# A change to a kernel

A Trainium2 kernel in raw Bass. Each change is traced through the code before it is run; then its result is given, and at the end why.

## The inputs

The reference program's inputs, by name, type and shape:

~~~text
x: float32 [16, 100, 256]
ctx_768: float32 [16, 361, 192]
mask_BxS2_bk0: bool [16, 361]
g_xattn: float32 [4]
g_ffn: float32 [4]
L0_xattn_ln_x_g: float32 [192]
L0_xattn_ln_x_b: float32 [192]
L0_xattn_ln_l_g: float32 [256]
L0_xattn_ln_l_b: float32 [256]
L0_xattn_qn_g: float32 [64]
L0_xattn_kn_g: float32 [64]
L0_xattn_Wq: float32 [256, 256]
L0_xattn_Wkv: float32 [512, 192]
L0_xattn_Wlkv: float32 [512, 256]
L0_xattn_Wo: float32 [256, 256]
L0_xattn_bo: float32 [256]
L0_ffn_router_w: float32 [256, 8]
L0_ffn_router_b: float32 [8]
L0_ffn_w1: float32 [8, 256, 2048]
L0_ffn_b1: float32 [8, 2048]
L0_ffn_w2: float32 [8, 1024, 256]
L0_ffn_b2: float32 [8, 256]
L1_xattn_Wq: float32 [256, 512]
L1_xattn_Wk: float32 [192, 512]
L1_xattn_Wv: float32 [192, 512]
L1_xattn_Wo: float32 [512, 256]
L1_xattn_bo: float32 [256]
L1_ffn_Ws1: float32 [256, 128]
L1_ffn_Ws2: float32 [128, 256]
L1_ffn_W1: float32 [8, 256, 128]
L1_ffn_W2: float32 [8, 128, 256]
L1_ffn_Wr: float32 [256, 8]
L2_xattn_Wq: float32 [256, 256]
L2_xattn_Wk: float32 [256, 192]
L2_xattn_Wv: float32 [256, 192]
L2_xattn_Wo: float32 [256, 256]
L2_xattn_bo: float32 [256]
L2_ffn_gate_w: float32 [8, 256]
L2_ffn_weight: float32 [8, 256, 256]
L3_xattn_ln1_g: float32 [256]
L3_xattn_ln1_b: float32 [256]
L3_xattn_ln2_g: float32 [192]
L3_xattn_ln2_b: float32 [192]
L3_xattn_Wq: float32 [256, 256]
L3_xattn_bq: float32 [256]
L3_xattn_Wk: float32 [192, 256]
L3_xattn_bk: float32 [256]
L3_xattn_Wv: float32 [192, 256]
L3_xattn_bv: float32 [256]
L3_xattn_Wo: float32 [256, 256]
L3_xattn_bo: float32 [256]
L3_ffn_slot_init: float32 [64, 256]
L3_ffn_w1: float32 [512, 128]
L3_ffn_b1: float32 [128]
L3_ffn_w2: float32 [128, 64]
L3_ffn_b2: float32 [64]
L3_ffn_tau: float32 [1]
L3_ffn_Wih: float32 [768, 256]
L3_ffn_Whh: float32 [768, 256]
L3_ffn_bih: float32 [768]
L3_ffn_bhh: float32 [768]
L3_ffn_wq: float32 [256, 64]
L3_ffn_bq: float32 [64]
L3_ffn_wk: float32 [256, 64]
L3_ffn_bk: float32 [64]
L3_ffn_wv: float32 [256, 256]
L3_ffn_bv: float32 [256]
L3_ffn_ln_g: float32 [256]
L3_ffn_ln_b: float32 [256]
L3_ffn_wvp: float32 [256, 256]
L3_ffn_bvp: float32 [256]
L3_ffn_wo: float32 [256, 256]
L3_ffn_bo: float32 [256]
~~~

## The kernel

This version passes the check below. Parts that the changes do not touch are left out, as marked.

~~~python
from contextlib import ExitStack
import concourse.bass as bass
from concourse import mybir
ALU = mybir.AluOpType
ACT = mybir.ActivationFunctionType
F32 = mybir.dt.float32
U8 = mybir.dt.uint8
U32 = mybir.dt.uint32
I32 = mybir.dt.int32
AXX = mybir.AxisListType.X
B, T, D = 16, 100, 256
NC, DC = 361, 192
P = 128
# ... lines 14 to 18 left out
LN_EPS = 1e-5
# ... lines 20 to 24 left out
PAIRS = (2, 4, 2, 0)
# ... lines 26 to 32 left out
STEPS = tuple(len(e) + sum(len(g) for g in gs) for e, gs in zip(EARLY, GROUPS))
NORMS = (2, 1, 1, 2)
MAXES = (2, 1, 1, 1)
E0, HID0 = 8, 1024
TILES0 = (B * T - E0) // P + E0
# ... lines 38 to 43 left out
ALONE = tuple(n for n in AHEAD if n < 8)
BY_STEP = {5: 0, 6: 1, 3: 4, 4: 3, 7: 2}
# ... lines 46 to 52 stand in the diff
SLOT_ROUNDS = B // (2 * SLOTS_AT_ONCE)
PICKED = 2 * B // SLOT_ROUNDS + 3
NTOK = B * T
TILES = -(-NTOK // P)
GROUP = 4 * T
# ... lines 58 to 78 left out
        self.sem, self.before = sem, before
# ... lines 80 to 87 left out
    counts.update(ctx_in0=16 * B, ctx_in1=16 * B, mask_in0=8 * B * (L == 0), mask_in1=8 * B * (L == 0), cleared=1)
# ... lines 89 to 105 left out
def wait_for(eng, signal, count):
    if isinstance(count, int) and count <= 0:
        return
    eng.wait_ge(signal.sem, signal.before + count)
def apart(eng):
    eng.nop(nofuse=True)
def wait_count(eng, sem, count):
    if isinstance(count, int) and count <= 0:
        return
    eng.wait_ge(sem, count)
def pipelined(eng, prepare, attend, finish, n=B):
    prepare(0, 0)
    attend(0, 0, True)
    attend(1, 1, True)
    with eng.Fori(1, n // 2 - 1) as i:
        attend(2 * i, 0, True)
        attend(2 * i + 1, 1, True)
    attend(n - 2, 0, True)
    attend(n - 1, 1, False)
    finish(n - 1, 1)
# ... lines 126 to 134 left out
def in_turn(eng, one, n=B):
    one(0, 0)
    one(1, 1)
    with eng.Fori(1, n // 2) as i:
        one(2 * i, 0)
        one(2 * i + 1, 1)
def flamingo_kernel(nc, a, out):
    ctx = ExitStack()
    with ctx:
        def sb(name, shape, dt=F32):
            return ctx.enter_context(nc.sbuf_tensor(name, shape, dt))
        def ps(name, shape):
            return ctx.enter_context(nc.psum_tensor(name, shape, F32))
        X = sb("X", [P, B, D])
        ident = sb("ident", [P, P])
        gates = sb("gates", [P, 8])
        x_st6 = sb("x_st6", [P, B, 6])
        neg_half = sb("neg_half", [P, 32])
        work = sb("work", [P, WORK])
        bank = [ps(f"bank{i}", [P, 512]) for i in range(8)]
# ... lines 155 to 157 left out
            def take(self, *shape, dt=F32):
                n = 1
                for s in shape:
                    n *= s
                words = n if dt in (F32, U32, I32) else (n + 3) // 4
                v = work[:, self.at:self.at + words]
                self.at += words
                assert self.at <= WORK, self.at
                if dt != F32:
                    v = v.bitcast(dt)[:, 0:n]
                names = " ".join("abcd"[:len(shape)])
                sizes = {"abcd"[i]: s for i, s in enumerate(shape)}
                return v.rearrange(f"p ({names}) -> p {names}", **sizes)
        loads = []
# ... lines 172 to 219 left out
        ew0 = resident(1, "F0_router_w", 2)
        eb0 = row(1, "F0_router_b")
# ... lines 222 to 229 left out
        loaded = [ctx.enter_context(nc.semaphore(f"weights_loaded_{p}")) for p in range(8)]
        n_loads = [0] * 8
# ... lines 232 to 236 left out
        at = []
        for L in range(4):
            before = {n: sum(raised_by_attention(k)[n] for k in range(L)) for n in raised_by_attention(0)}
            at.append(Named(**{n: Signal(sem, before[n]) for n, sem in shared.by_name.items()}))
        mx0 = signals(nc, ctx, "routed", "ln_x rstd_x x_turned x_copied logits route "
# ... lines 242 to 251 left out
        area = Area()
# ... lines 253 to 257 left out
        XN = [area.take(D) for _ in range(2)]
# ... lines 259 to 264 left out
        OT = area.take(4, T)
# ... lines 266 to 279 left out
        KT, V = zip(*[(area.take(2048), area.take(2048)) for _ in range(2)])
# ... lines 281 to 287 left out
        R_bank = bank[5]
        J_bank = (bank[6], bank[7])
        area = Area()
        Fmv, Frs = area.take(B, 2), area.take(B)
        normed = area.at
        FX = [area.take(D) for _ in range(2)]
        FXT = [area.take(2, T) for _ in range(2)]
        LG = [area.take(8) for _ in range(2)]
        V8 = [area.take(8) for _ in range(2)]
        I8 = [area.take(8, dt=U32) for _ in range(2)]
# ... lines 298 to 301 left out
        mixture = area.at
        TXI = area.take(TILES0, dt=I32)
# ... lines 304 to 311 stand in the diff
        NT = [area.take(E0) for _ in range(4)]
        TE = area.take(TILES0, E0)
# ... lines 314 to 316 left out
        area.at = ct_end
# ... lines 318 to 326 left out
        area.at = kv_at
        W1 = [area.take(2, 2 * HID0) for _ in range(2)]
# ... lines 329 to 334 stand in the diff
        GLG, GV8, GI8 = area.take(TILES, 8), area.take(TILES, 8), area.take(TILES, 8, dt=U32)
# ... lines 336 to 340 left out
        area.at = mixture
# ... lines 342 to 350 left out
        area.at = pairs_at
        def pair_buffers(k):
            w = Named(AL=area.take(2, NS), ALP=ALP[k], ALT=area.take(T), AS=area.take(2), AR=area.take(2), DEN=area.take(1),
                      AX=area.take(1), AU=area.take(1), AI=area.take(1), y6=area.take(6), ymv=area.take(2), yrs=area.take(1))
            at, more = area.at, w.by_name
# ... lines 356 to 386 left out
        for dst, n in ((SI, "slot_init2"), (Sb1, "b1"), (Sbq, "bq"), (Sbk, "bk"), (Sg, "ln_g"), (Sb, "ln_b"), (BD, "apart"),
                       (SW2, "w2")):
            slot_loads.append((dst, a["F3_" + n]))
        for dst, n in ((SIT, "slot_initT2"), (SW1, "w1"), (SWih, "WihT"), (SWhh, "WhhT"), (SWq, "wq"), (SWk, "wk"),
                       (SWv, "wv"), (SWvp, "wvp"), (SWo, "wo")):
            slot_loads.append((dst, a["F3_" + n].rearrange("(c p) n -> p c n", p=P)))
        for dst, n in ((Sbih, "bih"), (Sbhh, "bhh"), (Sb2, "b2"), (Sbv, "bv"), (Sbvp, "bvp"), (Sbo, "bo"), (TAU[:, 0:1], "tau")):
# ... lines 394 to 403 left out
        def begin(eng, p):
            if p > 0:
                eng.wait_ge(ended, 4 * p)
# ... lines 407 to 412 left out
        def _(sp):
            sp.dma_start(gates[:, :], a["gates"].rearrange("(o n) -> o n", o=1).broadcast_to([P, 8])).then_inc(start.gates, 16)
            sp.dma_start(ident[:, :], a["ident"]).then_inc(start.consts, 16)
            def first_loads():
                sp.dma_start(X[0:T, :, :], a["x"].rearrange("b t d -> t b d")).then_inc(start.x_loaded, 16)
                for q, dst, src in loads:
                    if q == 0:
                        sp.dma_start(dst, src, allow_slow_non_contiguous=True).then_inc(loaded[q], 16)
            def later_loads():
                sp.wait_ge(start.zeros, 2)
# ... lines 423 to 429 stand in the diff
                    sp.dma_start(dst, src).then_inc(mx3.w_in, 16)
            def store(i, j):
                s = mx0
                sp.wait_ge(s.y_copied, i + 1)
                apart(sp)
                sp.dma_start(sorted_y[bass.ds(i * P, P), :], YR[j][:, :]
# ... lines 436 to 439 left out
            def attention(L):
# ... lines 441 to 445 left out
                def load(t, j):
# ... lines 447 to 462 left out
                    else:
                        wait_for(sp, s.proj, STEPS[L] * (t - 1))
                        apart(sp)
# ... lines 466 to 472 left out
                if L == 1:
# ... lines 474 to 479 stand in the diff
                    load(2 * i, 0)
# ... lines 481 to 483 left out
            def routed_experts():
                begin(sp, 1)
                s = mx0
                sp.wait_ge(s.places, PLACED)
                def rows(i, j):
                    sp.dma_start(TR[j][:, :], sorted_x[bass.ds(i * P, P), :]).then_inc((s.rows_in0, s.rows_in1)[j], 16)
# ... lines 490 to 541 left out
            begin(sp, PHASES)
            for p in range(PHASES):
                if n_loads[p]:
                    sp.wait_ge(loaded[p], 16 * n_loads[p])
            sp.dma_start(out.rearrange("b t d -> t b d"), X[0:T, :, :]).then_inc(stored, 16)
            sp.wait_ge(stored, 16)
        @block.gpsimd
        def _(pool):
            nc.gpsimd.memset(zeros[:, :], 0.0).then_inc(start.zeros, 1)
# ... lines 551 to 556 stand in the diff
                                                 bass.IndirectOffsetOnAxis(PI[0:T, t:t + 1], 0)
                                                 ).then_inc((mx0.gathered0, mx0.gathered1, mx0.gathered2, mx0.gathered3)[group], 16)
            def attention(L):
                s = at[L]
                if L != 1:
                    begin(pool, 2 * L)
                def norms(t, j):
                    if L in (0, 3):
                        wait_for(pool, s.ln_ctx, 10 * t + 7)
# ... lines 566 to 571 stand in the diff
                def rms(t, j):
                    for n, step in enumerate(RMS_STEPS):
                        k = BY_STEP[step]
                        wait_for(pool, s.qk_rms, 10 * t + 2 * n + 2)
                        nc.gpsimd.tensor_tensor(rr[j][:, 4 * k:4 * k + 4], rr[j][:, 4 * k:4 * k + 4], neg_half[:, 0:4],
                                                ALU.pow).then_inc(s.rqk.sem, 1)
                        v = QK[j][:, k, :].rearrange("p (h w) -> p h w", w=HWID[0])
                        r = rr[j][:, 4 * k:4 * k + 4].rearrange("p (n o) -> p n o", o=1).broadcast_to([P, 4, HWID[0]])
                        wait_for(pool, s.rqk, 5 * t + n + 1)
                        nc.gpsimd.tensor_tensor(v, v, r, ALU.mult).then_inc(s.qk_scaled.sem, 1)
# ... lines 582 to 587 stand in the diff
                    rows_back(0)
                    rows_back(1)
# ... lines 590 to 604 left out
            def rstd_x(s, p, last=True):
                begin(pool, p)
                pool.wait_ge(s.ln_x, B + 1)
                nc.gpsimd.tensor_tensor(Frs[0:T, :], Frs[0:T, :], neg_half[0:T, 0:B], ALU.pow).then_inc(s.rstd_x, 1)
                if last:
# ... lines 610 to 616 stand in the diff
                    nc.gpsimd.indirect_dma_start(sorted_x, bass.IndirectOffsetOnAxis(PI[0:T, t:t + 1], 0), XR0[0:T, t, :],
                                                 None).then_inc(s.scattered, 16)
# ... lines 619 to 622 left out
            def add_rows(s):
                for b in range(B):
                    for i in range(b * T // P, ((b + 1) * T - 1) // P + 1):
                        pool.wait_ge((s.moved0, s.moved1)[i % 2], moved_by(i))
                    nc.gpsimd.tensor_tensor(X[0:T, b, :], X[0:T, b, :], YB[0:T, b, :], ALU.add).then_inc(s.resid, 1)
# ... lines 628 to 634 left out
            def slot_mixer():
# ... lines 636 to 638 left out
                pool.wait_ge(s.ln_x, 2 * B + 1)
# ... lines 640 to 656 left out
        def _(act):
            act.wait_ge(start.gates, 16)
            nc.scalar.activation(gates[:, :], gates[:, :], ACT.Tanh).then_inc(start.gates_done, 1)
            act.wait_ge(loaded[0], 16 * n_loads[0])
            nc.scalar.mul(qg0s[:, :], q_gain[:, :], HWID[0] ** -0.5).then_inc(start.scaled, 1)
            act.wait_ge(start.scaled, 1)
            def attention(L):
# ... lines 664 to 741 left out
                def o_copy(t, j):
                    wait_for(act, s.o_turned, t + 1)
                    wait_for(act, s.out, t)
                    if L == 3:
                        for c in range(2):
                            m = CW[c]
# ... lines 748 to 753 stand in the diff
                                       ).then_inc(s.o_copied.sem, 1)
                def v_copy(t, j):
                    wait_for(act, s.valued, t + 1)
                    for m in range(2):
                        ins = nc.scalar.activation(OT[:, 2 + m, :], R_bank[:, m * T:(m + 1) * T], ACT.Identity,
                                                   bias=bv3[:, m:m + 1])
                    ins.then_inc(s.v_copied.sem, 1)
                def prepare(t, j):
                    for n in steps_of(L, t):
                        step(t, j, n)
                def attend(t, j, more):
                    started = not (isinstance(t, int) and t == 0)
                    if L == 3:
                        if started:
                            o_copy(t - 1, 1 - j)
                        if more:
                            step(t + 1, 1 - j, 0)
                        exp(t, j, 0)
                        if started:
                            v_copy(t - 1, 1 - j)
                    else:
                        exp(t, j, 0)
                        exp(t, j, 1)
                        if started:
                            o_copy(t - 1, 1 - j)
                    for n in EARLY[L]:
                        if more and not (L == 3 and n == 0):
                            step(t + 1, 1 - j, n)
                    if PAIRS[L] == 0:
                        for h in range(H):
                            for n in GROUPS[L][h]:
                                if more:
                                    step(t + 1, 1 - j, n)
                            if h + 2 < H:
                                exp(t, j, h + 2)
                    for p in range(PAIRS[L]):
                        if p + 1 < PAIRS[L]:
                            exp(t, j, 2 * p + 2)
                            exp(t, j, 2 * p + 3)
                        for n in GROUPS[L][p]:
                            if more:
                                step(t + 1, 1 - j, n)
# ... lines 796 to 821 left out
                        step(1 if n < 8 else 0, 1 if n < 8 else 0, n)
                    three_deep(act, first_attend, finish)
# ... lines 824 to 833 stand in the diff
                               bank[u % 2][:, 0:4 * T].rearrange("p (m c t) -> p m c t", m=2, c=2)).then_inc(s.x_copied, 1)
            def exp_difference(s, n, lo, hi):
                act.wait_ge(s.route, n)
# ... lines 837 to 845 stand in the diff
                                   ).then_inc(s.rows_copied, 1)
                def tile(i, j, more):
                    for f in range(HID0 // P):
# ... lines 849 to 853 left out
                        if f == 4 and more:
# ... lines 855 to 972 left out
        def _(dve):
# ... lines 974 to 979 stand in the diff
                nc.vector.scalar_tensor_tensor(X[0:T, lo:hi, :], XR0[0:T, lo:hi, :], gates[0:T, 4:5], X[0:T, lo:hi, :],
                                               ALU.mult, ALU.add).then_inc(mx0.resid, 1)
                dve.wait_ge(mx0.resid, group + 1)
            def attention(L):
                s = at[L]
                H, W, NK, CH = HEADS[L], HWID[L], KEYS[L], CHUNKS[L]
                if L != 1:
                    begin(dve, 2 * L)
# ... lines 988 to 1006 left out
                if L > 0:
                    dve.wait_ge(loaded[2 * L], 16 * n_loads[2 * L])
                def ln_ctx_stats(t, j):
                    wait_for(dve, (s.ctx_in0, s.ctx_in1)[j], 32 * (t // 2 + 1))
                    b = 10 * t
                    for c in range(NCH):
                        nc.vector.bn_stats(st6[j][:, c, :], C[j][:, c, :]).then_inc(s.ln_ctx.sem, 1)
                    wait_for(dve, s.ln_ctx, b + 3)
                    apart(dve)
                    for c in range(NCH):
                        nc.vector.bn_aggr(mv[j][:, c, :], st6[j][:, c, :]).then_inc(s.ln_ctx.sem, 1)
                    wait_for(dve, s.ln_ctx, b + 6)
                    nc.vector.tensor_scalar(rs[j][:, 0:3], mv[j][:, 0:3, 1], LN_EPS, None, ALU.add).then_inc(s.ln_ctx.sem, 1)
                def ln_ctx_norm(t, j):
                    wait_for(dve, s.rstd_ctx, t + 1)
                    for c in range(NCH):
                        nc.vector.tensor_scalar(CNorm[j][:, c, :], C[j][:, c, :], mv[j][:, c, 0:1], rs[j][:, c:c + 1],
                                                ALU.subtract, ALU.mult).then_inc(s.ln_ctx.sem, 1)
                def ln_x(t, j, k):
                    b = 4 * (NORMS[L] * t + k)
                    src = X[0:T, bass.ds(t, 1), :] if k == 0 else XN[j][0:T, :]
                    if L == 0 and k == 0 and isinstance(t, int) and t == 0:
                        x_in()
                        dve.wait_ge(loaded[0], 16 * n_loads[0])
# ... lines 1031 to 1038 left out
                def ln_x_norm(t, j, k):
                    src = X[0:T, bass.ds(t, 1), :] if k == 0 else XN[j][0:T, :]
                    dst = XN[j] if k == 0 else XN2[j]
                    wait_for(dve, s.rstd_x, NORMS[L] * t + k + 1)
                    nc.vector.tensor_scalar(dst[0:T, :], src, mv[j][0:T, 3, 0:1], rs[j][0:T, 3:4],
                                            ALU.subtract, ALU.mult).then_inc(s.ln_x.sem, 1)
# ... lines 1045 to 1059 left out
                def maximum(t, j, h):
# ... lines 1061 to 1063 left out
                    if L == 0:
# ... lines 1065 to 1072 left out
                        nc.vector.tensor_scalar(nmax[k][0:T, :], pmax[k][0:T, :], -1.0, None, ALU.mult).then_inc(s.maxed.sem, 1)
# ... lines 1074 to 1083 left out
                def o_scale(t, j):
# ... lines 1085 to 1088 left out
                    if H == 1:
                        nc.vector.tensor_scalar(O[0:T, 0:DC], O_bank[0:T, 0:DC], rinv[0:T, 0:1], None, ALU.mult
                                                ).then_inc(s.o_scaled.sem, 1)
                    else:
                        nc.vector.tensor_tensor(O[0:T, 0:H * W].rearrange("p (h w) -> p h w", h=H),
                                                O_bank[0:T, 0:H * W].rearrange("p (h w) -> p h w", h=H),
# ... lines 1095 to 1109 stand in the diff
                    ln_x(t, j, 0)
                    if L == 0 or (L == 3 and isinstance(t, int) and t == 0):
                        ln_ctx_norm(t, j)
                    ln_x_norm(t, j, 0)
                    if NORMS[L] == 2:
                        ln_x(t, j, 1)
                        ln_x_norm(t, j, 1)
                def prepare(t, j):
                    if L == 1:
                        add_back(0)
                    norms(0, 0)
                    norms(1, 1)
                    if L == 1:
                        add_back(1)
                def attend(t, j, more):
                    two_more = two_follow(t, more)
                    back = L == 1 and isinstance(t, int) and t == 0
                    maximum(t, j, 0)
                    if H > 1:
                        maximum(t, j, 1)
                    if L == 3 and more:
                        wait_for(dve, s.pv, t)
                        ln_ctx_norm(t + 1, 1 - j)
                    if two_more:
                        norms(t + 2, j)
                    started = not (isinstance(t, int) and t == 0)
                    if PAIRS[L] == 0:
                        for h in range(H):
                            probs_copy(t, j, h)
                            if h + 2 < H:
                                maximum(t, j, h + 2)
                            if h == 0 and started:
                                residual(t - 1, 1 - j)
                    for p in range(PAIRS[L]):
                        probs_copy(t, j, 2 * p)
                        probs_copy(t, j, 2 * p + 1)
                        if p + 1 < PAIRS[L]:
                            maximum(t, j, 2 * p + 2)
                            maximum(t, j, 2 * p + 3)
                        if p == 0 and started:
                            residual(t - 1, 1 - j)
                        if p in (1, 2) and back:
                            add_back(p + 1)
                    o_scale(t, j)
                def first_attend(t, q):
# ... lines 1155 to 1166 left out
                    if not (isinstance(t, int) and t == 0):
                        residual(t - 1, 1 - j)
                    if follows(t, 3):
                        ln_x_norm(t + 3, 1 - j, 0)
                        ln_x(t + 3, 1 - j, 1)
                    if follows(t, 2):
                        rms(t + 2, j, 0)
                        rms(t + 2, j, 1)
# ... lines 1175 to 1182 stand in the diff
                        mask_row(t + 2, j)
                        rms(t + 2, j, 4)
                    o_scale(t, j)
                if L == 0:
# ... lines 1187 to 1191 left out
                        rms(0, 0, n)
                    wait_for(dve, s.proj, order_of(0, 2) + 1)
# ... lines 1194 to 1199 stand in the diff
                end(dve)
            def x_stats(s, L):
                wait_for(dve, at[L].x_stats, B)
                for t in range(B):
                    nc.vector.bn_aggr(Fmv[0:T, t, :], x_st6[0:T, t, :]).then_inc(s.ln_x, 1)
# ... lines 1205 to 1215 stand in the diff
                                        ALU.subtract, ALU.mult).then_inc(s.ln_x, 1)
            def choose(s, n, lo, hi):
                m = hi - lo
                dve.wait_ge(s.logits, hi)
# ... lines 1220 to 1226 left out
                nc.vector.tensor_tensor(GED[:, 0, lo:hi], GV8[:, lo:hi, 1], GV8[:, lo:hi, 0], ALU.subtract).then_inc(s.route, 1)
                for i in range(lo, hi):
                    nc.vector.max_index(GI8[:, i, :], GV8[:, i, :], GLG[:, i, :]).then_inc(s.route, 1)
# ... lines 1230 to 1243 left out
            def weighted(out, w, lo, hi):
                m = hi - lo
                return nc.vector.tensor_tensor(out[:, lo:hi, :], out[:, lo:hi, :],
# ... lines 1247 to 1275 stand in the diff
                                        ALU.is_equal).then_inc(s.route, 1)
                def wide(v, dims):
                    return v.broadcast_to([P, *dims])
                dve.wait_ge(s.ranks, 1)
                dve.wait_ge(s.route, 3 * B + 2)
                nc.vector.tensor_copy(CUM[0][:, :, :], bank[3][:, 0:B * E0].rearrange("p (b e) -> p b e", b=B)
                                      ).then_inc(s.places, 1)
                n = 1
                for k, d in enumerate((1, 2, 4, 8)):
                    src, dst = CUM[k % 2], CUM[1 - k % 2]
                    dve.wait_ge(s.places, n)
                    nc.vector.tensor_copy(dst[:, 0:d, :], src[:, 0:d, :]).then_inc(s.places, 1)
                    nc.vector.tensor_tensor(dst[:, d:B, :], src[:, d:B, :], src[:, 0:B - d, :], ALU.add).then_inc(s.places, 1)
                    n += 2
                dve.wait_ge(s.places, 9)
                nc.vector.tensor_tensor(GT[:, :, :], wide(CUM[0][:, B - 1:B, :].rearrange("p o e -> p e o"), (E0, STEPS0)),
                                        wide(tile_starts[:, :].rearrange("p (o k) -> p o k", o=1), (E0, STEPS0)),
# ... lines 1293 to 1296 left out
                for k, d in enumerate((1, 2, 4)):
                    src, dst = NT[k], NT[k + 1]
                    dve.wait_ge(s.places, n)
                    nc.vector.tensor_copy(dst[:, 0:d], src[:, 0:d]).then_inc(s.places, 1)
                    nc.vector.tensor_tensor(dst[:, d:E0], src[:, d:E0], src[:, 0:E0 - d], ALU.add).then_inc(s.places, 1)
# ... lines 1302 to 1306 left out
                nc.vector.tensor_tensor(NT[1][:, :], NT[3][:, :], NT[0][:, :], ALU.subtract).then_inc(s.places, 1)
                nc.vector.tensor_tensor(CUM[1][:, :, :], CUM[0][:, :, :], bank[3][:, 0:B * E0].rearrange("p (b e) -> p b e", b=B),
                                        ALU.subtract).then_inc(s.places, 1)
                dve.wait_ge(s.places, 20)
                nc.vector.reduce_sum(TX[0][:, :], TE[:, :, :], axis=AXX).then_inc(s.places, 1)
                nc.vector.tensor_scalar(NT[2][:, :], NT[1][:, :], float(P), None, ALU.mult).then_inc(s.places, 1)
                nc.vector.tensor_tensor(PLACE[0:T, :, :], CUM[1][0:T, :, :],
                                        bank[2][0:T, 0:B * E0].rearrange("p (b e) -> p b e", b=B), ALU.add).then_inc(s.places, 1)
                dve.wait_ge(s.places, 23)
                nc.vector.tensor_scalar(TX[1][:, :], TX[0][:, :], float(E0 - 1), None, ALU.min).then_inc(s.places, 1)
# ... lines 1317 to 1321 left out
                nc.vector.tensor_tensor(PLACE[0:T, :, :], PLACE[0:T, :, :], OH[0:T, :, :], ALU.mult).then_inc(s.places, 1)
# ... lines 1323 to 1325 left out
                dve.wait_ge(s.xr_copied, B)
# ... lines 1327 to 1430 left out
            def slot_mixer():
# ... lines 1432 to 1551 left out
                def y_stats(u, k):
# ... lines 1553 to 1555 left out
                    nc.vector.scalar_tensor_tensor(w.Y[:, :], bank[2 * k + 1][:, 0:D], w.AI[:, 0:1], w.S[:, :],
                                                   ALU.mult, ALU.add).then_inc(s.y_stats, 1)
                    dve.wait_ge(s.y_stats, 4 * u + 1)
                    nc.vector.bn_stats(w.y6[:, :], w.Y[:, :]).then_inc(s.y_stats, 1)
                    dve.wait_ge(s.y_stats, 4 * u + 2)
                    apart(dve)
                    nc.vector.bn_aggr(w.ymv[:, :], w.y6[:, :]).then_inc(s.y_stats, 1)
                    dve.wait_ge(s.y_stats, 4 * u + 3)
                    nc.vector.tensor_scalar(w.yrs[:, :], w.ymv[:, 1:2], LN_EPS, None, ALU.add).then_inc(s.y_stats, 1)
# ... lines 1565 to 1573 left out
                def residual(u, k):
                    dve.wait_ge(s.out, u + 1)
                    dve.wait_ge(s.bo_added, u + 1)
                    xt = X[0:T, 2 * u:2 * u + 2, :]
                    nc.vector.scalar_tensor_tensor(xt, bank[2 * k][0:T, :].rearrange("p (m d) -> p m d", m=2), gates[0:T, 7:8], xt,
                                                   ALU.mult, ALU.add).then_inc(s.resid, 1)
# ... lines 1580 to 1595 left out
                else:
                    (routed_experts, squared_experts, linear_experts, slot_mixer)[p // 2]()
# ... lines 1598 to 1603 stand in the diff
                VN = 512 if L == 1 else 256
                MQ = 4 if L == 1 else 2
                if L != 1:
                    begin(pe, 2 * L)
                wait_for(pe, s.cleared, 1)
                pe.wait_ge(loaded[2 * L], 16 * n_loads[2 * L])
                def step(t, q, n):
                    j = q % 2
                    if L == 0:
                        dst = J_bank[parity_of(t, j, n)]
                        wait_for(pe, s.copied, order_of(t, n) - 1)
                    else:
                        place = place_of(L, t, n)
                        dst = J_bank[(j * STEPS[L] + place) % 2]
# ... lines 1618 to 1628 left out
                    def x_turn():
                        wait_for(pe, s.ln_x, 4 * NORMS[L] * (t + 1))
                        src = XN2[j] if NORMS[L] == 2 else XN[j]
                        for c in range(2):
                            ins = tr(dst[:, c * T:(c + 1) * T], src[0:T, c * P:(c + 1) * P], ident[0:T, 0:T])
                        return ins
# ... lines 1635 to 1740 left out
                def o_turn(t, j):
                    wait_for(pe, s.o_scaled, 2 * (t + 1))
                    wait_for(pe, s.resid, 2 * t)
# ... lines 1744 to 1749 stand in the diff
                    for m in range(2):
                        for c in range(2):
                            ins = nc.tensor.matmul(R_bank[:, m * T:(m + 1) * T], wv[3][0:CW[c], c, m * P:(m + 1) * P],
                                                   OT[0:CW[c], c, :], start=(c == 0), stop=(c == 1))
                    ins.then_inc(s.valued.sem, 1)
                def project(t, j):
                    if L == 3:
                        wait_for(pe, s.v_copied, t + 1)
                    else:
                        wait_for(pe, s.o_copied, t + 1)
                    M = H * W // P
# ... lines 1761 to 1766 stand in the diff
                        step(t, j, n)
                def attend(t, j, more):
                    started = not (isinstance(t, int) and t == 0)
                    scores(t, j, 0)
                    if H > 1:
                        scores(t, j, 1)
                    if started:
                        o_turn(t - 1, 1 - j)
                    for n in EARLY[L]:
                        if more:
                            step(t + 1, 1 - j, n)
                        if L == 3 and n == 0 and started:
                            value(t - 1, 1 - j)
                    if L == 3 and started:
                        project(t - 1, 1 - j)
                    if PAIRS[L] == 0:
                        probs_turn(t, j, 0)
                        for h in range(H):
                            if h + 2 < H:
                                scores(t, j, h + 2)
                            if h == 0 and L != 3 and started:
                                project(t - 1, 1 - j)
                            if h + 1 < H:
                                probs_turn(t, j, h + 1)
                            for n in GROUPS[L][h]:
                                if more:
                                    step(t + 1, 1 - j, n)
                            weigh(t, j, h)
                    for p in range(PAIRS[L]):
                        probs_turn(t, j, 2 * p)
                        probs_turn(t, j, 2 * p + 1)
                        if p == 0 and started:
                            project(t - 1, 1 - j)
                        if p + 1 < PAIRS[L]:
                            scores(t, j, 2 * p + 2)
                            scores(t, j, 2 * p + 3)
                        for n in GROUPS[L][p]:
                            if more:
                                step(t + 1, 1 - j, n)
                        weigh(t, j, 2 * p)
                        weigh(t, j, 2 * p + 1)
# ... lines 1808 to 1842 left out
                if L == 0:
                    for n in ALONE:
# ... lines 1845 to 1876 stand in the diff
                nc.tensor.matmul(bank[2][0:T, 0:B * E0], earlier[0:T, 0, :], choices, start=True, stop=True)
                nc.tensor.matmul(bank[3][:, 0:B * E0], ones[0:T, :], choices, start=True, stop=True).then_inc(s.ranks, 1)
                pe.wait_ge(s.places, PLACED)
                def rows_turn(i, j):
                    pe.wait_ge((s.rows_in0, s.rows_in1)[j], 16 * (i // 2 + 1))
                    wait_count(pe, s.rows_copied, i)
                    for c in range(2):
                        ins = nc.tensor.transpose(bank[0][:, c * P:(c + 1) * P], TR[j][:, c * P:(c + 1) * P], ident[:, :])
                    ins.then_inc(s.rows_turned, 1)
                def tile(i, j, more):
# ... lines 1887 to 1911 left out
            def pair_turn(s, u):
                wait_count(pe, s.x_copied, u - 1)
                for m in range(2):
                    pe.wait_ge(s.ln_x, B + 1 + 2 * u + m + 1)
# ... lines 1916 to 1918 left out
                ins.then_inc(s.x_turned, 1)
            def turned(i):
                return -(-(i * P + tile_rows(i)) // (2 * T))
            def tile_logits(s, w, i):
                pe.wait_ge(s.x_copied, turned(i))
# ... lines 1924 to 1927 left out
                ins.then_inc(s.logits, 1)
            def squared_experts():
# ... lines 1930 to 1942 left out
                def down(i):
                    k = tile_rows(i)
                    for c in range(1 + E1):
                        q = 5 * i + c // 2
                        if c == 0:
                            last = (i * P + k - 1) // GROUP
# ... lines 1949 to 2164 left out
    for L in range(4):
# ... lines 2166 to 2186 left out
~~~

## The check

Each version is built for the chip and then run in the instruction-level simulator with its race detector on. The run must end, and the outputs must be finite and agree with the reference within bounds. A version can fail by a data race, a semaphore race, a deadlock, NaN or inf, wrong values, a read of memory that it has not written, or a refusal by the build. The simulator fills memory that was never written with NaN and refuses most reads of bytes that still belong to an earlier tile.

## Change 1, to the kernel above

~~~diff
--- before.py
+++ after.py
@@ -46,7 +46,8 @@
 RMS_STEPS = tuple(n for n in ALONE if n in BY_STEP)
 PHASES = 8
 PLACED = 29
-WORK = 26720
+WORK = 26740
+ROUTER_AT, LOGITS_AT = 256, 456
 BATCHES_BACK = ((0, 2), (2, 6), (6, 11), (11, B))
 KEYS_FIRST = (1, 3, 4, 5, 6, 7, 8, 0, 2)
 SLOTS_AT_ONCE = 4
@@ -304,8 +305,6 @@
         PI = area.take(B, dt=I32)
         assert area.at <= ct_at
         OH = area.take(B, E0)
-        LGA, V8A, I8A = area.take(B, E0), area.take(B, 8), area.take(B, 8, dt=U32)
-        I1 = area.take(B)
         CUM = [area.take(B, E0) for _ in range(2)]
         PLACE = area.take(B, E0)
         GT = area.take(E0, STEPS0)
@@ -329,6 +328,9 @@
         assert area.at == kv_end
         area.at = attention_end
         XR0 = area.take(B, D)
+        Rst6, Rmv, Rrs = area.take(6), area.take(2), area.take(1)
+        LG0, V80, I80, I1 = area.take(E0), area.take(8), area.take(8, dt=U32), area.take(B)
+        RX = KT[0][:, 4 * P * PAIRS[0]:4 * P * PAIRS[0] + D]
         area.at = normed
         GX = [area.take(D) for _ in range(4)]
         GXT = area.take(2, NTOK)
@@ -423,7 +425,7 @@
                 sp.dma_start(sorted_x.rearrange("(i p) d -> p i d", p=P),
                              zeros[:, :].rearrange("p (o d) -> p o d", o=1).broadcast_to([P, TILES0, D])).then_inc(mx0.zeroed, 16)
                 for q, dst, src in loads:
-                    if q > 0:
+                    if q > 1:
                         sp.dma_start(dst, src, allow_slow_non_contiguous=True).then_inc(loaded[q], 16)
             def load_slot_weights():
                 for dst, src in slot_loads:
@@ -474,6 +476,9 @@
                     last_stores()
                 if L == 0:
                     first_loads()
+                    for q, dst, src in loads:
+                        if q == 1:
+                            sp.dma_start(dst, src, allow_slow_non_contiguous=True).then_inc(loaded[1], 16)
                 if L == 3:
                     load_slot_weights()
                 with sp.Fori(1, B // 2) as i:
@@ -551,6 +556,9 @@
             nc.gpsimd.memset(ones[:, :], 1.0).then_inc(start.zeros, 1)
             nc.gpsimd.memset(neg_half[:, :], -0.5).then_inc(start.neg_half, 1)
             pool.wait_ge(start.neg_half, 1)
+            def router_rstd(t):
+                wait_count(pool, mx0.ln_x, 3 * t + 2)
+                nc.gpsimd.tensor_tensor(Rrs[0:T, :], Rrs[0:T, :], neg_half[0:T, 0:1], ALU.pow).then_inc(mx0.rstd_x, 1)
             def rows_back(group):
                 for t in range(*BATCHES_BACK[group]):
                     nc.gpsimd.indirect_dma_start(XR0[0:T, t, :], None, sorted_y,
@@ -566,6 +574,8 @@
                         nc.gpsimd.tensor_tensor(rs[j][:, 0:3], rs[j][:, 0:3], neg_half[:, 0:3], ALU.pow
                                                 ).then_inc(s.rstd_ctx.sem, 1)
                     for k in range(NORMS[L]):
+                        if L == 0 and k == 1 and (not isinstance(t, int) or t > 3):
+                            router_rstd(t - 4)
                         wait_for(pool, s.ln_x, 4 * (NORMS[L] * t + k) + 3)
                         nc.gpsimd.tensor_tensor(rs[j][0:T, 3:4], rs[j][0:T, 3:4], neg_half[0:T, 0:1], ALU.pow
                                                 ).then_inc(s.rstd_x.sem, 1)
@@ -582,6 +592,8 @@
                 def attend(t, q):
                     if follows(t, 3):
                         norms(t + 3, (q + 3) % 2)
+                    else:
+                        router_rstd(t - 1)
                     if follows(t, 2):
                         rms(t + 2, q % 2)
                 if L == 1:
@@ -610,7 +622,7 @@
                     end(pool)
             def routed_experts():
                 s = mx0
-                rstd_x(s, 1, last=False)
+                router_rstd(B - 1)
                 pool.wait_ge(s.places, PLACED)
                 pool.wait_ge(s.zeroed, 16)
                 for t in range(B):
@@ -748,6 +760,10 @@
                             ins = nc.scalar.activation(OT[0:m, c, :], R_bank[0:m, c * T:(c + 1) * T], ACT.Identity,
                                                        bias=ctx_bias[3][0:m, c:c + 1], scale=ctx_gain[3][0:m, c:c + 1])
                         ins.then_inc(s.o_copied.sem, 1)
+                    elif L == 0 and not (isinstance(t, int) and t == 0):
+                        nc.scalar.copy(OT[:, :, :].rearrange("p (g m) t -> p g (m t)", g=2),
+                                       R_bank[:, :].rearrange("p (g n) -> p g n", g=2)[:, :, 0:2 * T]
+                                       ).then_inc(s.o_copied.sem, 1)
                     else:
                         m = 4 if L == 1 else 2
                         nc.scalar.copy(OT[:, 0:m, :], R_bank[:, 0:m * T].rearrange("p (m t) -> p m t", m=m)
@@ -824,10 +840,6 @@
                 else:
                     pipelined(act, prepare, attend, finish)
                 end(act)
-            def x_copy(s, t, j):
-                act.wait_ge(s.x_turned, t + 1)
-                nc.scalar.copy(FXT[j][:, :, :], bank[0][:, 0:2 * T].rearrange("p (c t) -> p c t", c=2)
-                               ).then_inc(s.x_copied, 1)
             def pair_copy(s, u):
                 act.wait_ge(s.x_turned, u + 1)
                 nc.scalar.copy(GXT[:, :, 2 * T * u:2 * T * (u + 1)].rearrange("p c (m t) -> p m c t", m=2),
@@ -837,9 +849,9 @@
                 nc.scalar.activation(GED[:, 1, lo:hi], GED[:, 0, lo:hi], ACT.Exp).then_inc(s.exped, 1)
             def routed_experts():
                 s = mx0
-                begin(act, 1)
-                act.wait_ge(loaded[1], 16 * n_loads[1])
-                in_turn(act, lambda t, j: x_copy(s, t, j))
+                act.wait_ge(s.x_turned, 1)
+                nc.scalar.copy(OT[:, 2:4, :], R_bank[:, ROUTER_AT:ROUTER_AT + 2 * T].rearrange("p (c t) -> p c t", c=2)
+                               ).then_inc(s.x_copied, 1)
                 def rows_copy(i, j):
                     act.wait_ge(s.rows_turned, i + 1)
                     nc.scalar.copy(TT[j][:, :, :], bank[0][:, 0:2 * P].rearrange("p (c t) -> p c t", c=2)
@@ -974,6 +986,32 @@
             def x_in():
                 dve.wait_ge(start.x_loaded, 16)
                 dve.wait_ge(start.gates_done, 1)
+            def router_stats(t):
+                wait_for(dve, at[0].x_stats, t + 1)
+                apart(dve)
+                nc.vector.bn_aggr(Rmv[0:T, :], Rst6[0:T, :]).then_inc(mx0.ln_x, 1)
+                wait_count(dve, mx0.ln_x, 3 * t + 1)
+                nc.vector.tensor_scalar(Rrs[0:T, :], Rmv[0:T, 1:2], LN_EPS, None, ALU.add).then_inc(mx0.ln_x, 1)
+            def router_norm(t):
+                wait_count(dve, mx0.rstd_x, t + 1)
+                nc.vector.tensor_scalar(RX[0:T, :], X[0:T, bass.ds(t, 1), :].rearrange("p o d -> p (o d)"),
+                                        Rmv[0:T, 0:1], Rrs[0:T, :], ALU.subtract, ALU.mult).then_inc(mx0.ln_x, 1)
+            def router_keep(t):
+                wait_count(dve, mx0.ln_x, 3 * (t + 1))
+                nc.vector.tensor_copy(XR0[0:T, bass.ds(t, 1), :].rearrange("p o d -> p (o d)"), RX[0:T, :]).then_inc(mx0.xr_copied, 1)
+            def router_logits(t):
+                nc.vector.tensor_tensor(LG0[0:T, :], R_bank[0:T, LOGITS_AT:LOGITS_AT + E0], eb0[0:T, :], ALU.add).then_inc(mx0.route, 1)
+            def router_best(t):
+                wait_count(dve, mx0.route, 4 * t + 1)
+                apart(dve)
+                nc.vector.max(V80[0:T, :], LG0[0:T, :]).then_inc(mx0.route, 1)
+            def router_which(t):
+                wait_count(dve, mx0.route, 4 * t + 2)
+                apart(dve)
+                nc.vector.max_index(I80[0:T, :], V80[0:T, :], LG0[0:T, :]).then_inc(mx0.route, 1)
+            def router_index(t):
+                wait_count(dve, mx0.route, 4 * t + 3)
+                nc.vector.tensor_copy(I1[0:T, bass.ds(t, 1)], I80[0:T, 0:1]).then_inc(mx0.route, 1)
             def add_back(group):
                 lo, hi = BATCHES_BACK[group]
                 dve.wait_ge((mx0.gathered0, mx0.gathered1, mx0.gathered2, mx0.gathered3)[group], 16 * (hi - lo))
@@ -1095,15 +1133,27 @@
                                                 rinv[0:T, 0:H].rearrange("p (h o) -> p h o", o=1).broadcast_to([T, H, W]),
                                                 ALU.mult).then_inc(s.o_scaled.sem, 1)
                 def residual(t, j):
+                    routed = L == 0 and not (isinstance(t, int) and t == 0)
                     wait_for(dve, s.out, t + 1)
                     nc.vector.tensor_tensor(RO[0:T, :], R_bank[0:T, 0:D], bo[L][0:T, :], ALU.add).then_inc(s.resid.sem, 1)
+                    if routed:
+                        router_logits(t - 1)
                     wait_for(dve, s.resid, 2 * t + 1)
                     xt = X[0:T, bass.ds(t, 1), :].rearrange("p o d -> p (o d)")
                     nc.vector.scalar_tensor_tensor(xt, RO[0:T, :], gates[0:T, L:L + 1], xt, ALU.mult, ALU.add
                                                    ).then_inc(s.resid.sem, 1)
+                    if routed:
+                        router_best(t - 1)
                     wait_for(dve, s.resid, 2 * t + 2)
                     apart(dve)
-                    nc.vector.bn_stats(x_st6[0:T, bass.ds(t, 1), :].rearrange("p o n -> p (o n)"), xt).then_inc(s.x_stats.sem, 1)
+                    stats = Rst6[0:T, :] if L == 0 else x_st6[0:T, bass.ds(t, 1), :].rearrange("p o n -> p (o n)")
+                    nc.vector.bn_stats(stats, xt).then_inc(s.x_stats.sem, 1)
+                    if routed:
+                        router_which(t - 1)
+                    if L == 0:
+                        router_stats(t)
+                    if routed:
+                        router_index(t - 1)
                 def norms(t, j):
                     if L in (0, 3):
                         ln_ctx_stats(t, j)
@@ -1175,8 +1225,12 @@
                         rms(t + 2, j, 2)
                     if follows(t, 3):
                         ln_x_norm(t + 3, 1 - j, 1)
+                    if not (isinstance(t, int) and t == 0):
+                        router_norm(t - 1)
                     if follows(t, 2):
                         rms(t + 2, j, 3)
+                    if not (isinstance(t, int) and t == 0):
+                        router_keep(t - 1)
                     probs_copy(t, j, 2)
                     probs_copy(t, j, 3)
                     if follows(t, 2):
@@ -1194,6 +1248,7 @@
                     norms(2, 0)
                     for n in range(5):
                         rms(1, 1, n)
+                    dve.wait_ge(loaded[1], 16 * n_loads[1])
                     three_deep(dve, first_attend, residual)
                 else:
                     pipelined(dve, prepare, attend, residual)
@@ -1205,11 +1260,6 @@
                 dve.wait_ge(s.ln_x, B)
                 nc.vector.tensor_scalar(Frs[0:T, :], Fmv[0:T, :, 1], LN_EPS, None, ALU.add).then_inc(s.ln_x, 1)
                 dve.wait_ge(s.rstd_x, 1)
-            def x_norm(s, t, j):
-                wait_count(dve, s.x_turned, t - 1)
-                nc.vector.tensor_scalar(FX[j][0:T, :], X[0:T, bass.ds(t, 1), :].rearrange("p o d -> p (o d)"),
-                                        Fmv[0:T, bass.ds(t, 1), 0:1].rearrange("p o n -> p (o n)"),
-                                        Frs[0:T, bass.ds(t, 1)], ALU.subtract, ALU.mult).then_inc(s.ln_x, 1)
             def pair_norm(s, t):
                 wait_count(dve, s.x_turned, t // 2 - 1)
                 nc.vector.tensor_scalar(GX[t % 4][0:T, :], X[0:T, t, :], Fmv[0:T, t, 0:1], Frs[0:T, t:t + 1],
@@ -1247,29 +1297,13 @@
                                                w.rearrange("p (m o) -> p m o", o=1).broadcast_to([P, m, 8]), ALU.mult)
             def routed_experts():
                 s = mx0
-                begin(dve, 1)
-                dve.wait_ge(loaded[1], 16 * n_loads[1])
-                x_stats(s, 0)
-                def prepare(t, j):
-                    x_norm(s, t, j)
-                    dve.wait_ge(s.ln_x, B + 1 + t + 1)
-                    nc.vector.tensor_copy(XR0[0:T, bass.ds(t, 1), :].rearrange("p o d -> p (o d)"), FX[j][0:T, :]
-                                          ).then_inc(s.xr_copied, 1)
-                def attend(t, j, more):
-                    if more:
-                        prepare(t + 1, 1 - j)
-                    dve.wait_ge(s.logits, t + 1)
-                    nc.vector.tensor_tensor(LGA[0:T, bass.ds(t, 1), :].rearrange("p o e -> p (o e)"), bank[1][0:T, 0:E0],
-                                            eb0[0:T, :], ALU.add).then_inc(s.route, 1)
-                pipelined(dve, prepare, attend, lambda t, j: None)
-                dve.wait_ge(s.route, B)
-                for t in range(B):
-                    nc.vector.max(V8A[0:T, t, :], LGA[0:T, t, :]).then_inc(s.route, 1)
-                dve.wait_ge(s.route, 2 * B)
-                for t in range(B):
-                    nc.vector.max_index(I8A[0:T, t, :], V8A[0:T, t, :], LGA[0:T, t, :]).then_inc(s.route, 1)
-                dve.wait_ge(s.route, 3 * B)
-                nc.vector.tensor_copy(I1[0:T, :], I8A[0:T, :, 0]).then_inc(s.route, 1)
+                router_norm(B - 1)
+                router_keep(B - 1)
+                dve.wait_ge(s.logits, 1)
+                router_logits(B - 1)
+                router_best(B - 1)
+                router_which(B - 1)
+                router_index(B - 1)
                 dve.wait_ge(s.route, 3 * B + 1)
                 nc.vector.tensor_tensor(OH[0:T, :, :], iota[0:T, :].rearrange("p (o e) -> p o e", o=1).broadcast_to([T, B, E0]),
                                         I1[0:T, :].rearrange("p (b o) -> p b o", o=1).broadcast_to([T, B, E0]),
@@ -1598,6 +1632,17 @@
         @block.tensor
         def _(pe):
             pe.wait_ge(start.consts, 16)
+            def router_turn(t):
+                wait_count(pe, mx0.ln_x, 3 * (t + 1))
+                for c in range(2):
+                    ins = nc.tensor.transpose(R_bank[:, ROUTER_AT + c * T:ROUTER_AT + (c + 1) * T],
+                                              RX[0:T, c * P:(c + 1) * P], ident[0:T, 0:T])
+                return ins
+            def router_logits():
+                for c in range(2):
+                    ins = nc.tensor.matmul(R_bank[0:T, LOGITS_AT:LOGITS_AT + E0], OT[:, 2 + c, :], ew0[:, c, :],
+                                           start=(c == 0), stop=(c == 1))
+                return ins
             def attention(L):
                 s = at[L]
                 H, W, NK, CH = HEADS[L], HWID[L], KEYS[L], CHUNKS[L]
@@ -1744,6 +1789,8 @@
                     for m in range(H * W // P):
                         n, lo = (CW[m], m * HALF) if L == 3 else (P, m * P)
                         ins = nc.tensor.transpose(R_bank[0:n, m * T:(m + 1) * T], O[0:T, lo:lo + n], ident[0:T, 0:T])
+                    if L == 0 and not (isinstance(t, int) and t == 0):
+                        ins = router_turn(t - 1)
                     ins.then_inc(s.o_turned.sem, 1)
                 def value(t, j):
                     wait_for(pe, s.o_copied, t + 1)
@@ -1761,6 +1808,8 @@
                     for m in range(M):
                         ins = nc.tensor.matmul(R_bank[0:T, 0:D], OT[:, (2 if L == 3 else 0) + m, :], wo[L][:, m, :],
                                                start=(m == 0), stop=(m == M - 1))
+                    if L == 0 and not (isinstance(t, int) and t == 0):
+                        ins = router_logits()
                     ins.then_inc(s.out.sem, 1)
                 def prepare(t, j):
                     for n in steps_of(L, t):
@@ -1845,32 +1894,16 @@
                         step(0, 0, n)
                     for n in AHEAD:
                         step(1 if n < 8 else 0, 1 if n < 8 else 0, n)
+                    pe.wait_ge(loaded[1], 16 * n_loads[1])
                     three_deep(pe, first_attend, finish)
                 else:
                     pipelined(pe, prepare, attend, finish)
                 end(pe)
-            def x_turn(s, t, j):
-                pe.wait_ge(s.ln_x, B + 1 + t + 1)
-                wait_count(pe, s.x_copied, t)
-                for c in range(2):
-                    ins = nc.tensor.transpose(bank[0][:, c * T:(c + 1) * T], FX[j][0:T, c * P:(c + 1) * P], ident[0:T, 0:T])
-                ins.then_inc(s.x_turned, 1)
-            def logits(s, w, n_route, t, j):
-                pe.wait_ge(s.x_copied, t + 1)
-                wait_count(pe, s.route, n_route * (t - 1) + 1)
-                for c in range(2):
-                    ins = nc.tensor.matmul(bank[1][0:T, 0:8], FXT[j][:, c, :], w[:, c, :], start=(c == 0), stop=(c == 1))
-                ins.then_inc(s.logits, 1)
             def routed_experts():
                 s = mx0
-                begin(pe, 1)
-                pe.wait_ge(loaded[1], 16 * n_loads[1])
-                def attend(t, j, more):
-                    pe.wait_ge(s.x_copied, t + 1)
-                    if more:
-                        x_turn(s, t + 1, 1 - j)
-                    logits(s, ew0, 1, t, j)
-                pipelined(pe, lambda t, j: x_turn(s, t, j), attend, lambda t, j: None)
+                router_turn(B - 1).then_inc(s.x_turned, 1)
+                pe.wait_ge(s.x_copied, 1)
+                router_logits().then_inc(s.logits, 1)
                 pe.wait_ge(start.zeros, 2)
                 pe.wait_ge(s.route, 3 * B + 2)
                 choices = OH[0:T, :, :].rearrange("p b e -> p (b e)")
~~~

### Trace

1. The diff in order.
- WORK becomes 26740; ROUTER_AT=256 and LOGITS_AT=456 name columns of R_bank (bank 5).
- LGA, V8A, I8A and I1 leave the mixture area. Rst6, Rmv, Rrs, LG0, V80, I80 and I1 come after XR0. RX lies in KT[0] at 1024:1280.
- SP issues the q==1 loads right after `first_loads()`.
- Pool gets `router_rstd` (mx0.rstd_x), called in norms, in the late attends and once in routed_experts; its `begin` there goes.
- ACT's o_copy for L=0, t>0 moves four blocks; one copy into OT[:, 2:4] replaces the x_copy loop.
- DVE gets router_stats/norm/keep/logits/best/which/index (mx0.ln_x, xr_copied, route), called in residual, first_attend and routed_experts. The batched routing is removed.
- PE gets router_turn and router_logits inside o_turn and project. The x_turn/logits loop and `begin(pe, 1)` go.

2. Space. The take order of the new names is 6+2+1+8+8+8+16 = 49 words after XR0, with WORK 20 higher. The peak before this is not printed, so no total can be formed.

3. mx0.ln_x. `router_stats(t)` adds 2 and `router_norm(t)` adds 1. Trip t=0: the count is 0, bn_aggr makes 1, the wait `3 * t + 1` = 1 is met, tensor_scalar makes 2, Pool waits for 2, norm makes 3. Middle t=7: 22, 23, 24. Last t=15: 46, 47, 48. `router_turn` and `router_keep` wait for 3(t+1) = 3, 24, 48. Exact.

4. Does Pool deadlock? In attend(1), norms(4) calls router_rstd(0) between k=0 and k=1. DVE in attend(1) runs residual(0), which gives stats(0), before `ln_x(t + 3, 1 - j, 1)`; Pool's k=0 step does not need residual(0). So rstd(0) can run, and k=1 follows. At t=12, norms(15) serves router_rstd(11). At t=13, 14 and 15 the else branch serves 12, 13 and 14, and routed_experts serves 15. All 16 are issued once, in order. No cycle here.

5. R_bank layout. o_turn writes 0:200 and router_turn writes 256:456. ACT reads `"p (g n) -> p g n", g=2` with 0:2*T, so 0:200 and 256:456, into OT's four blocks of 100: the element counts match at 2x200. The router logits use 456:464, inside the bank's 512 words.

6. Does the logits matmul with start=True spoil the projection in the same bank? The Trainium skill's PSUM page says that a first matmul clears bits over the bank, not data. The projection group is already finished, so its sums stay. Both logits chunks share one group, with no other start between them.

7. R_bank ordering. project waits for o_copied, so ACT has read first. DVE's residual waits `s.out, t + 1`, now raised by the router matmul, the last in the queue. o_turn(t) waits `s.resid, 2 * t`; router_logits on DVE sits before the second resid increment, so it has read the bank by then on a strict FIFO engine. For the tail, router_turn(15) waits for ln_x 48, after residual(15) read the bank; x_turned then orders ACT, x_copied the matmul, and logits the DVE.

8. RX reuse. router_norm(t-1) overwrites what router_turn(t-2) read in o_turn(t-1). DVE first ran residual(t-1), which waited for out t, and that matmul follows the turn. At the end, residual(15) waited for out 16, after router_turn(14). Whether L=0 uses KT[0] beyond 1024 is in omitted lines. W1, also at kv_at, overlaps RX; the printed SP routed block waits for PLACED, which needs ranks from PE, behind router_turn(15).

9. Loads. DVE and PE wait for `loaded[1]` before three_deep, so eb0 and ew0 have landed. The later loop takes q > 1 only, so nothing is issued twice.

10. mx0.route. For each t the increments are router_logits, router_best, router_which and router_index: four. The inner waits agree: 4t+1, 4t+2, 4t+3. Residual(1) serves t=0 and reaches 4; residual(8) serves t=7 and reaches 32; residual(15) serves t=14 and reaches 60. The tail serves t=15 and reaches 64; the OH instruction then makes 65.

11. Which waits stayed from the removed block? There the counts were 16 logits, 16 max, 16 max_index and 1 copy: 49 = 3*B+1, and OH made 50 = 3*B+2. The unchanged lines are still `dve.wait_ge(s.route, 3 * B + 1)` before OH, and `pe.wait_ge(s.route, 3 * B + 2)` before the rank matmuls. With the new counts, 49 and 50 are both reached inside residual(13), which serves t=12 (48 to 52).

12. Does something else hold PE back from OH? PE runs `router_turn(B - 1).then_inc(s.x_turned, 1)`, waits x_copied 1, issues `router_logits().then_inc(s.logits, 1)`, then waits start.zeros 2 (raised by the opening memsets) and route 50. Route is already 60, because router_turn(15) needed ln_x 48, which DVE raises after residual(15). PE then issues `matmul(bank[2][0:T, 0:B * E0], earlier..., choices)` with choices = OH. Meanwhile DVE stands at `dve.wait_ge(s.logits, 1)`, with four routing instructions still ahead of its OH write. Nothing orders that write before PE's read; `ranks` only orders DVE after PE.

13. What does the read find? OH is in the overlaid work area from `ct_at` on, likely bytes used by attention 0, though the alias layout is partly omitted. PE therefore reads old bytes there, and DVE's later OH write is unordered with both matmuls. The DVE side has the same flaw: router_index(15) writes I1[:, 15] and OH reads I1 after a wait for 49 that is long met. The Trainium skill's VectorE page says that such a same-engine read-after-write is not safe without a semaphore.

14. Remaining places. DVE's later `dve.wait_ge(s.route, 3 * B + 2)` before CUM is also stale. xr_copied gets 16 increments from router_keep, and `dve.wait_ge(s.xr_copied, B)` agrees. The s.logits wait for 1 matches its single increment.

15. Weighing. Pipeline counts, banks and RX close. The stale route thresholds do not: PE passes 50 at count 60 or more on every schedule and reads OH while its DVE write is unordered. The I1 read without a completed wait is second. Wrong places or NaN would be downstream effects; a NaN or unwritten-read report is possible only if the OH bytes were never filled. The forecast is a data race on OH, or on I1.

Verdict before the run: it fails with a data race (chance of passing: 4 in 100).

### Result

The version failed with a data race.

~~~text
RaceCondition: Single-core race (core 0)
READ(work) without proper synchronization with prior op WRITE(work) which is DVE instruction #941, but this READ is only synchronized with DVE instructions through #940.
Prior Instruction I-5945 : DVE TensorCopy wait:S[routed_route]>=63 out=[dt.float32@work_set+26730:[[26740, 100], [1, 1]]] in=[dt.uint32@work_set+26707:[[26740, 100], [1, 1]]]  update:S[routed_route]++1
[cut]
~~~

## Trying a fix

Step 13 found this fault: the message's `wait:S[routed_route]>=63` copy is `router_index(15)` into I1, and the reader held only through DVE #940 fits the OH read. OH must wait for 64, `4 * B`; PE and CUM, steps 12 and 14, need 65. The message is cut.

~~~diff
--- before.py
+++ after.py
@@ -1305,5 +1305,5 @@
                 router_which(B - 1)
                 router_index(B - 1)
-                dve.wait_ge(s.route, 3 * B + 1)
+                dve.wait_ge(s.route, 4 * B)
                 nc.vector.tensor_tensor(OH[0:T, :, :], iota[0:T, :].rearrange("p (o e) -> p o e", o=1).broadcast_to([T, B, E0]),
                                         I1[0:T, :].rearrange("p (b o) -> p b o", o=1).broadcast_to([T, B, E0]),
@@ -1312,5 +1312,5 @@
                     return v.broadcast_to([P, *dims])
                 dve.wait_ge(s.ranks, 1)
-                dve.wait_ge(s.route, 3 * B + 2)
+                dve.wait_ge(s.route, 4 * B + 1)
                 nc.vector.tensor_copy(CUM[0][:, :, :], bank[3][:, 0:B * E0].rearrange("p (b e) -> p b e", b=B)
                                       ).then_inc(s.places, 1)
@@ -1906,5 +1906,5 @@
                 router_logits().then_inc(s.logits, 1)
                 pe.wait_ge(start.zeros, 2)
-                pe.wait_ge(s.route, 3 * B + 2)
+                pe.wait_ge(s.route, 4 * B + 1)
                 choices = OH[0:T, :, :].rearrange("p b e -> p (b e)")
                 nc.tensor.matmul(bank[2][0:T, 0:B * E0], earlier[0:T, 0, :], choices, start=True, stop=True)
~~~

Four increments for each of 16 batches give 64, and OH makes 65, so OH now waits for the last I1 write and PE waits for OH. No wait forms a cycle, because the 64 need nothing from the rank matmuls. Space is unchanged. The remaining risk is another fault behind the first: a left-out wait on the old counts, or an overlay in `work` that the removed `begin` calls used to guard. A pass is likely. Chance of passing: 85 in 100.

The patched version passed the check.

The run confirms that the three thresholds together pass the check; the patched version was not run on a chip. It cures the fault, undoes none of the change and gives up only overlap that was unsafe. "PE and CUM, steps 12 and 14, need 65" is false of CUM: `ranks` comes after PE's wait for 65, so that hunk adds no order. No run tested a hunk alone.

## Why change 1 failed

The deciding rule is on the Trainium skill's VectorE page: a read after a write on the same engine, with no explicit drain between, needs a wait, and an unwaited read of a just-written tail was measured stale. A chip could be harmed, and by PE's early read too (not run). Before the change, the removed code made 16+16+16+1 = 49 increments, so `dve.wait_ge(s.route, 3 * B + 1)` covered the whole index copy exactly.

The trace in hindsight. Steps 10 and 11 decided it: 4·16 = 64 against waits of 49 and 50. Step 13 found the reported pair. Step 15 put the read of `I1` second, behind the one of OH, while the message reports the write to `I1`; its forecast named both, and both faults are real. Step 13's "from `ct_at` on" is not supported: after `assert area.at <= ct_at`, OH starts at or below `ct_at`. The message's offsets settle the space doubt of step 2 for the names after XR0: `I1`, the last of them, ends before word 26731, under 26740. Step 8 on KT[0], and step 13 on what OH's bytes held, rested on left-out lines. The patched version has neither the `I1` nor the OH fault.

To carry over. When a change alters how many increments each item gives a semaphore, recompute every remaining absolute wait on it, on all engines, including a DVE wait that guards DVE's own last write.
